# A change to a kernel

A Trainium2 kernel in raw Bass. Each change is traced through the code before it is run; then its result is given, and at the end why.

## The inputs

From the reference program:

~~~python
kernel_name = 'mk_gnn_preln_d4_gnn_r16_56ef97'
~~~

The reference program's inputs, by name, type and shape:

~~~text
x: float32 [3125, 128]
src: int32 [100000]
dst: int32 [100000]
edge_weight: float32 [100000]
L0_gnn_W_msg: float32 [2, 256, 256]
L0_gnn_b_msg: float32 [2, 256]
L0_gnn_W_ih: float32 [2, 384, 256]
L0_gnn_W_hh: float32 [2, 384, 128]
L0_gnn_b_ih: float32 [2, 384]
L0_gnn_b_hh: float32 [2, 384]
L1_gnn_W: float32 [128, 128]
L1_gnn_b: float32 [128]
L2_gnn_W_src: float32 [128, 128]
L2_gnn_b_src: float32 [128]
L2_gnn_W_dst: float32 [128, 128]
L2_gnn_b_dst: float32 [128]
L2_gnn_W_v: float32 [128, 128]
L2_gnn_b_v: float32 [128]
L3_gnn_W1: float32 [128, 128]
L3_gnn_b1: float32 [128]
L3_gnn_W_self: float32 [128, 128]
L3_gnn_W_neigh: float32 [128, 128]
L3_gnn_b_sage: float32 [128]
L3_gnn_W2: float32 [128, 128]
L3_gnn_b2: float32 [128]
~~~

## The kernel

This version passes the check below. Parts that the changes do not touch are left out, as marked.

~~~python
import concourse.bass as bass
from concourse import mybir
from contextlib import ExitStack
N = 3125
E = 100000
P = 128
F = 128
NBR = -(-N // P)
NB = 28
NG = NB // 4
TAIL = N - (NBR - 1) * P
TILE = 128
# ... lines 13 to 17 left out
EB = 7
TR = EB * P
FULL = E // TILE
# ... lines 21 to 24 left out
WIN = 256
NT = -(-E // TILE)
NW = NT // 2
NCH = 7
CW = 512
# ... lines 30 to 36 left out
NQ = NCH * len(GRP)
NTL = NCH * NBR
# ... lines 39 to 46 stand in the diff
    ctx = ExitStack()
    with ctx:
        def sb(name, shape, dt=f32):
            return ctx.enter_context(nc.sbuf_tensor(name, shape, dt))
        def sem(name):
            return ctx.enter_context(nc.semaphore(name))
        def dram(name, shape, dt=f32):
            return nc.dram_tensor(name, shape, dt).ap()
        cut_d = dram("cut_d", (TR * TILE,), bf16)
# ... lines 56 to 61 stand in the diff
        run_d = dram("run_d", (NC * CE + NB * P, F))
        run_z = run_d.rearrange("(p k e) f -> p k (e f)", p=P, e=7)
        frac_d = dram("frac_d", (NC * CE, 2 * F))
        X = sb("X", [P, NBR, F])
# ... lines 66 to 70 left out
        HT = HTx[:, 0:NB * P]
        AT = V[:, :, :].rearrange("p b c -> p (b c)")
        VT = sb("VT", [P, NB * P])
# ... lines 74 to 82 left out
        ident = sb("ident", [P, P])
        ones = sb("ones", [P, P])
        dst_i, src_i, w_t, dst_f = (VT[:, k * TR:(k + 1) * TR].rearrange("p (b e) -> p b e", e=TILE) for k in range(4))
        dst_i, src_i = dst_i.bitcast(i32), src_i.bitcast(i32)
        src_e = sb("src_e", [P, TR])
        head_e = sb("head_e", [P, TR])
        w_e = sb("w_e", [P, TR])
        prev_i = sb("prev_i", [P, EB], i32)
# ... lines 91 to 94 left out
        onesb = sb("onesb", [P, TILE], bf16)
# ... lines 96 to 104 left out
        gate_i = sb("gate_i", [1, 32], i32)
# ... lines 106 to 116 left out
        carry = HTx[0:1, 2 * TR:3 * TR + 1]
        cprev = sb("cprev", [P, EB])
        bmul = sb("bmul", [3, NBR * P])
        split3 = sb("split3", [P, NBR, F], bf16)
        iota_c = sb("iota_c", [P, CW])
# ... lines 122 to 131 stand in the diff
        ST = sb("ST", [P, 2, CE])
        OSF = sb("OSF", [P, 2, CT, 2 * F])
# ... lines 134 to 142 left out
        big = G[:, :, :, :].rearrange("p a b c -> p (a b c)")
# ... lines 144 to 153 left out
        lead = V[:, EB:2 * EB, :]
        head_t = V[:, 2 * EB:3 * EB, :]
        S_t = V[:, 3 * EB:4 * EB, :]
        m2 = M2[:, :, :, :].rearrange("p a b c -> p (a b c)")
        src_f, first_t = (m2[:, k * TR:(k + 1) * TR].rearrange("p (b e) -> p b e", e=TILE) for k in range(2))
# ... lines 159 to 169 stand in the diff
        degb = big[:, 0:NBR * P]
        dst_t, prev_t, col_t, tmp_t, sel = vf[:, 0:784], vf[:, 784:784 + 785], vf[:, 1570:1570 + 784], vf[:, 2356:2356 + 784], vf[:, 3140:3140 + P]
        pay = D01[:, :, :].rearrange("p a b -> p (a b)")[:, 0:4 * NW].rearrange("p (w k u) -> p w k u", k=2, u=2)
        mk = masks[:, :, :, :].rearrange("p a b c -> p (a b c)")
        xsp = mk[:, 0:3 * CW].rearrange("p (m k f) -> p m k f", m=3, f=F)
# ... lines 175 to 179 left out
        ring = [osf[:, 0:2048], osf[:, 2048:4096], ST[:, :, :].rearrange("p a b -> p (a b)").bitcast(bf16),
                mring[:, :, :].rearrange("p a b -> p (a b)")]
        PS = ctx.enter_context(nc.psum_tensor("PS", [P, 8, 512], f32))
# ... lines 183 to 189 left out
        prevld = sem("prevld")
        cst2 = sem("cst2")
        cst = sem("cst")
        pst = sem("pst")
        maskst = sem("maskst")
# ... lines 195 to 203 stand in the diff
        dnm = sem("dnm")
        degd = sem("degd")
# ... lines 206 to 265 left out
        filled = sem("filled")
        runz = sem("runz")
# ... lines 268 to 278 stand in the diff
        cnst = [sem(f"cnst{k}") for k in range(4)]
        cld = [sem(f"cld{k}") for k in range(4)]
# ... lines 281 to 292 left out
        BQ, B2 = 0, 384
        SZ = NBR * P * CW
# ... lines 295 to 303 stand in the diff
            for tile, name in ((src_i, "src"), (dst_i, "dst"), (w_t, "edge_weight")):
                nfull = FULL // P
                sp.dma_start(tile[:, 0:nfull, :], a[name][0:nfull * P * TILE].rearrange("(b p e) -> p b e", p=P, e=TILE)).then_inc(eld, 16)
                sp.dma_start(tile[0:FULL - nfull * P, nfull, :], a[name][nfull * P * TILE:FULL * TILE].rearrange("(p e) -> p e", e=TILE)).then_inc(eld, 16)
                sp.dma_start(tile[FULL - nfull * P:FULL - nfull * P + 1, nfull, 0:REST], a[name][FULL * TILE:E].rearrange("(o e) -> o e", o=1)).then_inc(eld, 16)
            def fill(j):
                sp.dma_start(adj_d[j * SZ:(j + 1) * SZ, :].rearrange("(p k c) u -> p k (c u)", p=P, c=CW),
                             rb[:, 0:2 * CW].unsqueeze(1).to_broadcast([P, NBR, 2 * CW])).then_inc(fsem[j], 16)
            sp.wait_ge(zeroed, 1)
            fill(ORDER[0])
# ... lines 314 to 319 stand in the diff
            sp.dma_start(cut_d.rearrange("(b p e) -> p b e", p=P, e=TILE), cut_t).then_inc(maskst, 16)
            sp.wait_ge(segm, 1)
            sp.dma_start(seg_d.rearrange("(b p e) -> p b e", p=P, e=TILE), seg_t).then_inc(segst, 16)
            sp.wait_ge(wsumd, 1)
            sp.dma_start(wsum_d.rearrange("(b p e) o -> p b (e o)", p=P, e=TILE), S_t).then_inc(wsumst, 16)
            for k in range(4):
                sp.dma_start(run_z[:, k * 29:(k + 1) * 29, :], rb[:, 0:896].unsqueeze(1).to_broadcast([P, 29, 896])).then_inc(runz, 16)
# ... lines 327 to 329 left out
            def cnt_load(q):
                j, (b0, nb) = ORDER[q // len(GRP)], GRP[q % len(GRP)]
                sp.dma_start(ring[q % 4][:, 0:nb * CW].rearrange("p (b c) -> p b c", c=CW), cnt_d[j, :, b0:b0 + nb, :]).then_inc(cld[q % 4], 16)
            def cnt_store(q):
                j, (b0, nb) = FIRST[q // len(GRP)], GRP[q % len(GRP)]
# ... lines 335 to 341 stand in the diff
                        j = FIRST[n // NBR]
                        sp.wait_ge(gdn, sp.value_load(gate_i[0:1, NSG + j:NSG + j + 1], min_val=1, max_val=NSG) if j < 6 else NSG)
# ... lines 344 to 364 left out
            def att_pass():
                sp.wait_ge(segst, 16)
                def load(h, c):
                    at = bass.ds(c * CE, CE)
                    sp.dma_start(GZ[:, h, :, :], run_d[at, :].rearrange("(k e) f -> e k f", e=TILE)).then_inc(gld[h], 16)
                    sp.dma_start(mring[:, h, :], cut_d[at].partition_broadcast(P)).then_inc(gld[h], 16)
                    sp.dma_start(sring[:, h, :], seg_d[at].partition_broadcast(P)).then_inc(gld[h], 16)
                def store(q, c):
                    sp.wait_ge(ev, c + 1)
                    sp.dma_start(frac_d[bass.ds(c * CE, CE), :].rearrange("(k e) f -> e k f", e=TILE), OSF[:, q, :, :]).then_inc(odma[q], 16)
                for h in range(R):
                    load(h, h)
                def body(i, first, last):
                    for h in range(R):
                        c = i * R + h
                        if not last:
                            sp.wait_ge(dif, c + 1)
                            load(h, c + R)
                        if not (first and h < 2):
                            store(h % 2, c - 2)
# ... lines 385 to 399 left out
            sp.wait_ge(tfg, 16 * EB)
# ... lines 401 to 410 left out
            sp.dma_start(out[0:(NBR - 1) * P, :].rearrange("(j p) f -> p j f", p=P), X[:, 0:NBR - 1, :]).then_inc(zsem, 16)
            sp.dma_start(out[(NBR - 1) * P:N, :], X[0:TAIL, NBR - 1, :]).then_inc(zsem, 16)
            sp.wait_ge(zsem, 32)
        @block.gpsimd
        def _(pool):
            pool.memset(ident[:, :], 0.0).then_inc(cst, 1)
# ... lines 417 to 419 left out
            pool.affine_select(out=nident[:, :], in_=nident[:, :], compare_op=ALU.not_equal, fill=-1.0, base=0,
                               pattern=[[-1, P]], channel_multiplier=1).then_inc(cst2, 1)
            pool.iota(nval_i[:, :], pattern=[[P, NB]], base=0, channel_multiplier=1).then_inc(cst, 1)
            pool.memset(sel, 0.0).then_inc(cst2, 1)
            pool.wait_ge(cst2, 3)
            pool.affine_select(out=sel, in_=sel, compare_op=ALU.not_equal, fill=1.0, base=1 - P,
                               pattern=[[0, P]], channel_multiplier=1).then_inc(cst2, 1)
            pool.iota(xcol_i.rearrange("p (w k) -> p w k", k=2), pattern=[[1, 392], [0, 2]], base=X0, channel_multiplier=0).then_inc(cst2, 1)
            pool.memset(tri[:, :], 1.0).then_inc(cst2, 1)
            pool.wait_ge(cst2, 6)
            pool.affine_select(out=tri[:, :], in_=tri[:, :], compare_op=ALU.is_gt, fill=0.0, base=0,
                               pattern=[[1, P]], channel_multiplier=-1).then_inc(cst2, 1)
            pool.iota(iota_c[:, :].bitcast(i32), pattern=[[1, CW]], base=0, channel_multiplier=0).then_inc(cst2, 1)
            pool.wait_ge(cst, 1)
            pool.affine_select(out=ident[:, :], in_=ident[:, :], compare_op=ALU.not_equal, fill=1.0, base=0,
# ... lines 435 to 454 stand in the diff
                pool.wait_ge(wsumst, 16)
                for j in range(NBR):
                    rows_of(wlast[:, j:j + 1], wsum_d, last_i[:, j:j + 1], wg)
            def att_pass():
                pool.wait_ge(mev, MEV_L2 + NG)
                for j in range(NBR):
                    pool.indirect_dma_start(run_d, bass.IndirectOffsetOnAxis(ap=head_i[:, j:j + 1], axis=0), V[:, j, :], None).then_inc(zsc, 16)
# ... lines 462 to 484 left out
        def _(pe):
# ... lines 486 to 501 left out
            for n, (tab, ready, b0) in enumerate(((src_f, srcd, 0), (w_t, srcd, 2), (dst_f, dstd, 4))):
                pe.wait_ge(ready, 1)
                for b in range(EB):
                    last = nc.tensor.transpose(PS[:, b0 + b // 4, (b % 4) * P:(b % 4 + 1) * P], tab[:, b, :], ident[:, :])
                last.then_inc(pst, 1)
            pe.wait_ge(cst2, 4)
# ... lines 508 to 540 stand in the diff
                if n >= 2:
                    pe.wait_ge(tre, n - 1)
# ... lines 543 to 566 left out
            for b in range(EB):
                last = nc.tensor.transpose(PS[:, 4 + b // 4, (b % 4) * P:(b % 4 + 1) * P], head_t[:, b, :], ident[:, :])
# ... lines 569 to 577 stand in the diff
                    if ci >= 2:
                        pe.wait_ge(aev0, ci - 1)
# ... lines 580 to 602 left out
                pe.wait_ge(fadd, NCH)
# ... lines 604 to 606 left out
                pe.wait_ge(aev0, NCH)
                pe.wait_ge(dgr, NCH)
# ... lines 609 to 612 left out
            def dense_pass(d, tile, after):
                f = {"n": 0}
                def fold(bank, w):
# ... lines 616 to 618 left out
                    pe.wait_ge(ohd, NCH * d + f["n"])
# ... lines 620 to 623 left out
                for ci, j in enumerate(ORDER):
                    bank = 6 if ci == 0 else 4 + ci % 2
                    if ci >= 3:
                        pe.wait_ge(aev, NCH * (d - 1) + AEV[ci - 2])
# ... lines 628 to 655 left out
            def att_pass():
# ... lines 657 to 682 left out
                def body(i, first, final):
                    for h in range(R):
                        c, q = i * R + h, h % 2
                        if not (final and h == R - 1):
                            front(i + (h + 1) // R, (h + 1) % R, c + 1, first and h < 1)
                        pe.wait_ge(gfront, GF * c + 1)
                        if q == 0:
                            pe.wait_ge(carried, i * (R // 2) + h // 2 + 1)
                        if not (first and h < 2):
                            pe.wait_ge(gback, GB * (c - 2) + GB)
                        nc.tensor.matmul(PS[:, 4 + q, :], ident[:, :], RB[:, q * CE:(q + 1) * CE], start=True, stop=False)
                        nc.tensor.matmul(PS[:, 4 + q, :], nident[:, :], RB[:, q * CE + 1:(q + 1) * CE + 1], start=False, stop=False)
                        nc.tensor.matmul(PS[:, q, :], nident[:, :], RB[:, q * CE + 1:(q + 1) * CE + 1], start=False, stop=True, skip_group_check=True)
                        nc.tensor.matmul(PS[:, 4 + q, :], identb[:, :], mring[:, h, :], start=False, stop=True).then_inc(dif, 1)
                        if not (final and h == R - 1):
                            lift(1 - q, c + 1)
                            values((h + 1) % R, c + 1, first and h < 1)
                        if not (first and h < 2):
                            turn_back(q, c - 2, first)
# ... lines 702 to 781 left out
            def scale(g):
# ... lines 783 to 805 left out
        def _(act):
            state = {"tr": 0, "mm": 0, "gr": 0}
            def take(dests):
                for d in dests:
                    n = state["tr"]
                    act.wait_ge(tr, n + 1)
                    nc.scalar.activation(d, PS[:, 4 + n % 2, 0:d.free_size()], ACT.Copy).then_inc(tre, 1)
# ... lines 813 to 819 left out
            def take_agg(d, cols, raw, after):
                raw()
                nc.scalar.activation(xcols[:, 0:NW], PS[:, 6, X0 - 6 * CW:X0 - 6 * CW + NW], ACT.Copy).then_inc(xev, 1)
                for n, ci in enumerate([1, 0, 2, 3, 4, 5, 6]):
                    j, bank = ORDER[ci], 6 if ci == 0 else 4 + ci % 2
                    act.wait_ge(acc, NCH * (d - 1) + n + 1)
                    nc.scalar.activation(cols[:, j * CW:j * CW + KB(j) * P], PS[:, bank, 0:KB(j) * P], ACT.Copy).then_inc(aev, 1)
# ... lines 827 to 831 left out
            def att_pass():
                def fifth(q, c, young):
# ... lines 834 to 836 left out
                    nc.scalar.activation(Ee[:, q, :], PS[:, q, :], ACT.Relu, scale=-0.8).then_inc(ge, 1)
# ... lines 838 to 844 left out
                def body(i, first, final):
                    for h in range(R):
                        c, q = i * R + h, h % 2
                        if not (final and h == R - 1):
                            fifth(1 - q, c + 1, first and h < 1)
                        act.wait_ge(dif, c + 1)
                        nc.scalar.activation(PS[:, 4 + q, :], PS[:, 4 + q, :], ACT.Exp)
                        if not (first and h < 2):
                            act.wait_ge(gback, GB * (c - 2) + GB)
                        nc.scalar.activation(D01[:, q, CE:2 * CE], PS[:, q, :], ACT.Exp).then_inc(gx, 1)
                        if first and h >= 2:
                            take_out(q, c - 2, None)
                        elif not first:
                            take_out(q, c - 2, i * 2 + h // 2 - 1)
# ... lines 859 to 865 left out
            for t in range(2):
# ... lines 867 to 870 left out
                act.dma_start(bmcol[:, t, :], a["L0_gnn_b_msg"][t].rearrange("(q p) -> p q", p=P), allow_slow_non_contiguous=True).then_inc(ldw, 16)
# ... lines 872 to 874 left out
            for k, n in enumerate(("L1_gnn_W", "L3_gnn_W1", "L3_gnn_W_self", "L3_gnn_W_neigh", "L3_gnn_W2")):
                act.dma_start(WD[:, k, :], a[n]).then_inc(ldw, 16)
            act.dma_start(brow[0:1, B2:B2 + P], a["L3_gnn_b2"].rearrange("(o f) -> o f", o=1)).then_inc(ldw, 16)
            act.dma_start(bcol[:, 0:1], a["L3_gnn_b1"].rearrange("(f o) -> f o", o=1)).then_inc(ldw, 16)
# ... lines 879 to 891 stand in the diff
                act.dma_start(bgate[2:3, t, 0:256], a["L0_gnn_b_hh"][t:t + 1, 0:256]).then_inc(ldb, 16)
# ... lines 893 to 910 stand in the diff
                act.wait_ge(pwt, t + 1)
                for half in range(2):
                    nc.scalar.activation(US[:, t, half, :], PS[:, 6 + half, 0:384], ACT.Copy)
# ... lines 914 to 920 stand in the diff
                    act.wait_ge(gdone, (ci + 1) * len(GRP))
                    if ci == NCH - 1:
                        nc.scalar.activation(xcols[:, 0:NW], PS[:, s, X0 - 6 * CW:X0 - 6 * CW + NW], ACT.Copy)
                        nc.scalar.activation(xdeg[:, 0:NW], PS[:, 2 + s, X0 - 6 * CW:X0 - 6 * CW + NW], ACT.Copy).then_inc(xev, 1)
                    n = slice(j * CW, j * CW + KB(j) * P)
                    nc.scalar.activation(AT[:, n], PS[:, s, 0:KB(j) * P], ACT.Copy)
                    real = min(KB(j) * P, N - j * CW)
                    nc.scalar.activation(VT[:, j * CW:j * CW + real], PS[:, 2 + s, 0:real], ACT.Copy).then_inc(aev0, 1)
                for j in range(NCH):
                    act.wait_ge(fadd, j + 1)
                    n = slice(j * CW, j * CW + KB(j) * P)
                    nc.scalar.activation(bmul[0:1, n], degb[0:1, n], ACT.Copy).then_inc(dgr, 1)
            for r in range(2):
                if r:
                    take(groups(HT))
                def gates(g):
# ... lines 937 to 942 left out
                    nc.scalar.activation(omz.rearrange("p (k c) -> p k c", c=P)[:, n, :], PS[:, n, 128:256], ACT.Sigmoid, scale=-1.0).then_inc(gact, 1)
# ... lines 944 to 966 left out
            for g in range(NG):
# ... lines 968 to 972 left out
                nc.scalar.activation(V[:, 4 * g:4 * g + n, :], PS[:, 0:n, 256:384], ACT.Copy).then_inc(mev, 1)
# ... lines 974 to 977 left out
            for g in range(NG):
                act.wait_ge(mm, state["mm"] + 1)
                nc.scalar.activation(groups(VT)[g], PS[:, 6 + g % 2, 0:KB(g) * P], ACT.Relu, bias=bcol[:, 0:1]).then_inc(mev, 1)
# ... lines 981 to 983 left out
            for g in range(NG):
                act.wait_ge(mm, state["mm"] + 1)
                nc.scalar.activation(groups(HT)[g], PS[:, 6 + g % 2, 0:KB(g) * P], ACT.Relu, bias=bcol[:, 1:2]).then_inc(mev, 1)
                state["mm"] += 1
            for g in range(NG):
                act.wait_ge(mm, state["mm"] + 1)
                nc.scalar.activation(H[:, 4 * g:4 * g + KB(g), :], PS[:, 6 + g % 2, 0:KB(g) * P].rearrange("p (k c) -> p k c", c=P), ACT.Relu).then_inc(mev, 1)
                state["mm"] += 1
        @block.vector
        def _(dve):
            chain = {"n": 0}
            def step(ins):
                chain["n"] += 1
                ins.then_inc(nstep, 1)
                dve.wait_ge(nstep, chain["n"])
# ... lines 999 to 1003 left out
            v.memset(w_t[:, :, :], 0.0).then_inc(cleared, 4)
            v.memset(RB[:, :], 0.0).then_inc(zeroed, 1)
            v.memset(bgate[:, :, :], 0.0)
            v.memset(X[:, NBR - 1:NBR, :], 0.0).then_inc(cleared, 4)
# ... lines 1008 to 1012 left out
            step(v.memset(prev_t[:, 0:1], -1.0))
            dve.wait_ge(cst2, 8)
# ... lines 1015 to 1022 stand in the diff
            dve.wait_ge(cst, 4)
# ... lines 1024 to 1037 stand in the diff
            step(v.tensor_tensor(pairs(tmp_t), pairs(dst_t), pairs(prev_t[:, 0:784])[:, :, 0:1].to_broadcast([P, 392, 2]), ALU.is_equal))
            step(v.tensor_tensor(col_t, col_t, tmp_t, ALU.mult))
            step(v.tensor_tensor(col_t, col_t, dst_t, ALU.add))
            step(v.tensor_scalar(col_t, col_t, float(PADC), None, ALU.min))
            step(v.tensor_copy(tmp_t.bitcast(i32), col_t))
# ... lines 1043 to 1050 stand in the diff
            step(v.tensor_scalar(gate_i[:, 0:NSG], gate_i[:, 0:NSG], 9, None, ALU.logical_shift_right))
            step(v.tensor_copy(gate_f[:, 0:NSG], gate_i[:, 0:NSG]))
            step(v.tensor_scalar(gate_f[:, 0:NSG], gate_f[:, 0:NSG], 2.0, float(NCH), ALU.add, ALU.min))
            step(v.tensor_copy(gate_i[:, 0:NSG], gate_f[:, 0:NSG]))
# ... lines 1055 to 1057 left out
            v.tensor_copy(gate_i[:, NSG:NSG + 6], gate_f[:, NSG:NSG + 6]).then_inc(gated, 1)
            def bc(t):
                return t[:, 0:NBR].unsqueeze(2).to_broadcast([P, NBR, F])
            def layernorm(n):
# ... lines 1062 to 1065 left out
                step(v.tensor_tensor(h, c, c, ALU.mult))
                step(v.tensor_reduce(tmpn[:, 0:NBR], h, AX.X, ALU.add))
                v.tensor_scalar(tmpn[:, 0:NBR], tmpn[:, 0:NBR], 1.0 / F, EPS, ALU.mult, ALU.add).then_inc(lnv, 1)
                dve.wait_ge(lns, n)
# ... lines 1070 to 1101 stand in the diff
            step(v.tensor_tensor(keep_t[:, :, 0], dst_f[:, :, 0], prev_f[:, :], ALU.is_equal))
            v.tensor_scalar(cut_t, keep_t, BIG, -BIG, ALU.mult, ALU.add).then_inc(cutd, 1)
            for b in range(EB):
                v.tensor_tensor_scan(P_t[:, b, :], keep_t[:, b, :], w_t[:, b, :], 0.0, ALU.mult, ALU.add)
# ... lines 1106 to 1116 left out
            v.tensor_scalar(head_t, head_t, -1.0, None, ALU.add).then_inc(segm, 1)
# ... lines 1118 to 1121 left out
            v.tensor_tensor_scan(carry[:, 1:TR + 1], tails[:, 1, :], tails[:, 0, :], 0.0, ALU.mult, ALU.add).then_inc(carryd, 1)
            dve.wait_ge(pst, 6)
            step(v.tensor_copy(cprev[:, :], PS[:, 6, 0:EB]))
            for b in range(EB):
                last = v.scalar_tensor_tensor(S_t[:, b, :], lead[:, b, :], cprev[:, b:b + 1], P_t[:, b, :], ALU.mult, ALU.add)
            last.then_inc(wsumd, 1)
            dve.wait_ge(hdld, 64)
# ... lines 1129 to 1141 left out
            def split(h, scratch):
# ... lines 1143 to 1146 left out
                dve.sem_inc(hsr, 1)
# ... lines 1148 to 1151 left out
            def split_extras(d, bank):
# ... lines 1153 to 1157 left out
                v.tensor_tensor(x[2], xcols, x[1], ALU.subtract).then_inc(xrd, 1)
            def first_pass():
# ... lines 1160 to 1164 left out
                for n in range(NCH + 1):
# ... lines 1166 to 1169 left out
                    if n >= 1:
# ... lines 1171 to 1176 left out
                        v.tensor_tensor(VT[:, c], degb[:, c], HT[:, c], ALU.mult).then_inc(fadd, 1)
# ... lines 1178 to 1217 left out
            def unzip(ci):
                for b in range(NBR):
# ... lines 1220 to 1225 left out
                    v.tensor_copy(ring[q % 4][:, (b % 4) * CW:(b % 4 + 1) * CW], pairs[:, :, 3]).then_inc(cvt, 1)
            def att_pass():
# ... lines 1228 to 1230 left out
                dve.sem_inc(gstaged, 1)
# ... lines 1232 to 1235 left out
                def heads(i, h, c):
                    dve.wait_ge(gld[h], 48 * i + 48)
                    v.tensor_tensor(HM[:, h % 2, :].rearrange("p (k e) -> p k e", e=TILE),
                                    sring[:, h, :].rearrange("p (k e) -> p k e", e=TILE),
                                    head_e[:, bass.ds(c * CT, CT)].unsqueeze(2).to_broadcast([P, CT, TILE]),
                                    ALU.is_equal).then_inc(hm, 1)
                def weighted(h, c):
# ... lines 1243 to 1245 left out
                    v.tensor_tensor(NV[:, q, :], D01[:, q, CE:2 * CE], PS[:, 6 + q, :], ALU.mult).then_inc(gback, 1)
                def denominator(h, c, young, chunk0):
# ... lines 1248 to 1252 left out
                    v.tensor_tensor_scan(DN[:, q, :], PS[:, 4 + q, :], D01[:, q, CE:2 * CE], DN[:, 1 - q, CE - 1:CE], ALU.mult, ALU.add).then_inc(gback, 1)
                def numerator(h, c):
                    q = h % 2
                    dve.wait_ge(gback, GB * c + 1)
                    v.tensor_tensor_scan(ST[:, q, :], PS[:, 4 + q, :], NV[:, q, :], ST[:, 1 - q, CE - 1:CE], ALU.mult, ALU.add).then_inc(gback, 1)
                def body(i, first, final):
                    for h in range(R):
                        c, q, hb = i * R + h, h % 2, (h - 1) % R
                        has_back = not (first and h < 1)
                        dve.wait_ge(leaky, c + 1)
                        e0 = q * CE
                        if q == 0:
                            if not (first and h == 0):
                                dve.wait_ge(dif, c)
                            v.tensor_copy(RB[:, 0:1], RB[:, 2 * CE:2 * CE + 1]).then_inc(carried, 1)
                            dve.wait_ge(carried, i * (R // 2) + h // 2 + 1)
                        v.tensor_tensor_scan(RB[:, e0 + 1:e0 + CE + 1], mring[:, h, :], PS[:, q, :], RB[:, e0:e0 + 1], ALU.add, ALU.max).then_inc(gfront, 1)
                        if has_back:
                            weighted(hb, c - 1)
                        if has_back:
                            denominator(hb, c - 1, first and h < 3, first and h < 2)
                        if not (final and h >= 2):
                            heads(i + (h + 2) // R, (h + 2) % R, c + 2)
                        if has_back:
                            numerator(hb, c - 1)
# ... lines 1278 to 1287 left out
            dve.wait_ge(h_ready, 1)
            dve.wait_ge(maskst, 16)
# ... lines 1290 to 1296 stand in the diff
                    split(H[:, 0:NBR, :], V[:, 0:NBR, :])
                    dve.wait_ge(tre, TRE_R1)
                    v.tensor_tensor(VT[:, 0:NBR * P], degb, HT[:, 0:NBR * P], ALU.mult).then_inc(vtd, 1)
                def gates(g):
# ... lines 1301 to 1307 left out
                    v.tensor_tensor(cd, cd, PS[:, 0:KB(g), 256:384], ALU.add).then_inc(gdve, 1)
# ... lines 1309 to 1312 left out
                    v.tensor_tensor(H[:, kk, :], H[:, kk, :], tn, ALU.add).then_inc(gdve, 1)
                    st["gr"] += 1
                if r == 0:
# ... lines 1316 to 1319 left out
                    dve.sem_inc(h_ready, 1)
# ... lines 1321 to 1354 left out
            def scale(g):
                n = st["inv"]
                dve.wait_ge(inv, n + 1)
                dve.wait_ge(aev, NCH * 2 + AEV[ORDER.index(g)])
                c = slice(g * 512, g * 512 + KB(g) * P)
                v.tensor_tensor(AT[:, c], AT[:, c], PS[:, n % 2, 0:KB(g) * P], ALU.mult).then_inc(scl, 1)
# ... lines 1361 to 1363 left out
            v.tensor_tensor(X[:, r_, :], X[:, r_, :], H[:, r_, :], ALU.add).then_inc(osem, 1)
# ... lines 1365 to 1389 left out
~~~

## The check

Each version is built for the chip and then run in the instruction-level simulator with its race detector on. The run must end, and the outputs must be finite and agree with the reference within bounds. A version can fail by a data race, a semaphore race, a deadlock, NaN or inf, wrong values, a read of memory that it has not written, or a refusal by the build. The simulator fills memory that was never written with NaN and refuses most reads of bytes that still belong to an earlier tile.

## Change 1, to the kernel above

~~~diff
--- before.py
+++ after.py
@@ -39,8 +39,9 @@
 ADJ = NBR * P * MC
 GW = 17
 NSG = NW // GW
-WA = 132
-KR = 4
+NP = -(-NW // 2)
+PA = 66
+PC = 512
 def build(nc, a, out):
     f32, bf16, i32 = mybir.dt.float32, mybir.dt.bfloat16, mybir.dt.int32
     ALU, ACT, AX = mybir.AluOpType, mybir.ActivationFunctionType, mybir.AxisListType
@@ -56,6 +57,7 @@
         wsum_d = dram("wsum_d", (TR * TILE, 1))
         adj_d = dram("adj_d", (ADJ + NT * TILE, 2))
         cnt_d = dram("cnt_d", (NCH, P, NBR, CW), bf16)
+        row_d = dram("row_d", (3, 2, TR * TILE), bf16)
         tab_sv = dram("tab_sv", (NBR * P, 2 * F))
         tab_d = dram("tab_d", (NBR * P, F))
         seg_d = dram("seg_d", (TR * TILE,), bf16)
@@ -122,10 +124,7 @@
         hd_i = sb("hd_i", [P, 4], i32)
         hd = sb("hd", [P, 4])
         hdj = sb("hdj", [P, NCH, 4])
-        place = sb("place", [P, NW, 2], i32)
-        kst = sb("kst", [P, KR, 2])
-        wst = sb("wst", [P, KR, 2, 4], bf16)
-        dup = sb("dup", [P, 2, 2])
+        place = sb("place", [P, NT], i32)
         tri = sb("tri", [P, P])
         G = sb("G", [P, R, CT, 2 * F])
         mring = sb("mring", [P, R, CE], bf16)
@@ -159,11 +158,13 @@
         src_n = src_e[:, :].bitcast(i32)
         halves = AH[:, :, :].bitcast(bf16)
         split1, split2 = halves[:, :, 0:F], halves[:, :, F:2 * F]
-        off_f = big[:, 0:NT]
-        spare = big[:, 784:784 + NT]
-        wsp = big[:, 1568:1568 + 2 * NT].bitcast(bf16).rearrange("p (t c) -> p t c", c=4)
-        eqs = big[:, 3136:3136 + 512].bitcast(bf16).rearrange("p (s k e) -> p s k e", s=2, k=2)
-        eqt = big[:, 3648:3648 + 256].bitcast(bf16).rearrange("p (s k e) -> p s k e", s=2, k=2)
+        off_f = big[:, 0:TR]
+        noff = big[:, TR:2 * TR]
+        junk = big[:, 2 * TR:2 * TR + 256].bitcast(bf16).rearrange("p (s c) -> p s c", s=2)
+        wrow = big[:, 2048:2048 + 2 * PC].rearrange("p (s c) -> p s c", s=2)
+        apart = big[:, 3072:3072 + 2 * WIN].rearrange("p (s c) -> p s c", s=2)
+        pieces = HT[:, 0:3 * TR].bitcast(bf16).rearrange("p (m k c) -> p m k c", m=3, k=2)
+        rest = HT[:, 3 * TR:4 * TR]
         adj = big[:, 0:4 * 2 * CW].rearrange("p (s c u) -> p s c u", s=4, u=2)
         resid = big[:, 0:NBR * F].rearrange("p (b f) -> p b f", f=F)
         onehot = m2.bitcast(bf16).rearrange("p (s k c) -> p s k c", s=2, c=CW)
@@ -195,9 +196,16 @@
         gated = sem("gated")
         fsem = [sem(f"fsem{j}") for j in range(NCH)]
         opened = sem("opened")
-        sgr = [sem(f"sgr{k}") for k in range(2)]
+        sgr = [[sem(f"sgr{h}{k}") for k in range(2)] for h in range(2)]
         gdn = sem("gdn")
-        kstd = sem("kstd")
+        rowt = sem("rowt")
+        rowsd = sem("rowsd")
+        rowst = sem("rowst")
+        rld = [sem(f"rld{k}") for k in range(4)]
+        wcopy = sem("wcopy")
+        far = sem("far")
+        counted = sem("counted")
+        summed = sem("summed")
         fold0 = sem("fold0")
         fadd = sem("fadd")
         dgr = sem("dgr")
@@ -268,11 +276,6 @@
         hdld = sem("hdld")
         prep2 = sem("prep2")
         keyed = sem("keyed")
-        eqd = sem("eqd")
-        ddm = sem("ddm")
-        payd = sem("payd")
-        dupd = sem("dupd")
-        spr = sem("spr")
         tld = [sem(f"tld{k}") for k in range(4)]
         cvt = sem("cvt")
         tdone = sem("tdone")
@@ -295,9 +298,6 @@
         adj_v = adj_d[0:ADJ, :].rearrange("(j r c) u -> j r c u", j=NCH, c=CW)
         def KB(g):
             return min(4, NBR - 4 * g)
-        def over(start, stop, body):
-            for w0 in range(start, stop, KR):
-                body(w0, min(KR, stop - w0), w0 + KR < stop)
         @block.sync
         def _(sp):
             sp.wait_ge(cleared, 4)
@@ -314,6 +314,14 @@
             for k, j in enumerate(ORDER):
                 if k + 1 < NCH:
                     fill(ORDER[k + 1])
+                if k + 2 == NCH:
+                    ends = a["dst"][0:(NW - 1) * WIN].rearrange("(w e) -> w e", e=WIN)
+                    for i, (p0, w0, n) in enumerate(((1, 0, 127), (0, 127, 128), (0, 255, 128), (0, 383, NW - 1 - 383))):
+                        sp.dma_start(hd_i[p0:p0 + n, i:i + 1], ends[w0:w0 + n, WIN - 1:WIN], allow_slow_non_contiguous=True).then_inc(hdld, 16)
+                    ends = a["dst"][0:FULL * TILE].rearrange("(t e) -> t e", e=TILE)
+                    sp.dma_start(prev_i[1:P, 0:1], ends[0:P - 1, TILE - 1:TILE], allow_slow_non_contiguous=True).then_inc(prevld, 16)
+                    sp.dma_start(prev_i[:, 1:EB - 1], ends[P - 1:(EB - 1) * P - 1, TILE - 1:TILE].rearrange("(b p) o -> p (b o)", p=P), allow_slow_non_contiguous=True).then_inc(prevld, 16)
+                    sp.dma_start(prev_i[0:FULL - (EB - 1) * P + 1, EB - 1:EB], ends[(EB - 1) * P - 1:FULL, TILE - 1:TILE], allow_slow_non_contiguous=True).then_inc(prevld, 16)
                 sp.wait_ge(fsem[j], 16)
                 sp.sem_inc(filled, 1)
             sp.wait_ge(cutd, 1)
@@ -335,7 +343,8 @@
                 sp.wait_ge(cvt, (q // len(GRP)) * NBR + b0 + nb)
                 sp.dma_start(cnt_d[j, :, b0:b0 + nb, :], ring[q % 4][:, 0:nb * CW].rearrange("p (b c) -> p b c", c=CW)).then_inc(cnst[q % 4], 16)
             def unzip_pass():
-                sp.wait_ge(payd, NW)
+                sp.wait_ge(summed, NP)
+                sp.wait_ge(counted, NP)
                 q = 0
                 for n in range(NTL):
                     if n % NBR == 0:
@@ -435,20 +444,29 @@
                                pattern=[[-1, P]], channel_multiplier=1).then_inc(cst, 1)
             def rows_of(dest, table, idx, done):
                 pool.indirect_dma_start(dest, None, table, bass.IndirectOffsetOnAxis(ap=idx, axis=0)).then_inc(done, 16)
-            pool.iota(spare.bitcast(i32), pattern=[[TILE, NT]], base=ADJ, channel_multiplier=1).then_inc(spr, 1)
             def scatter():
+                def issue(k, g, w):
+                    pool.indirect_dma_start(adj_d, bass.IndirectOffsetOnAxis(ap=place[:, 2 * w + k:2 * w + k + 1], axis=0), pay[:, w, k, :], None).then_inc(sgr[k][g % 2], 16)
+                def landed(k, g):
+                    pool.wait_ge(sgr[k][g % 2], 16 * GW * (g // 2 + 1))
                 pool.wait_ge(gated, 1)
-                for g in range(NSG):
-                    pool.wait_ge(filled, pool.value_load(gate_i[0:1, g:g + 1], min_val=1, max_val=NCH))
-                    pool.sem_inc(opened, 1)
-                    for w in range(g * GW, (g + 1) * GW):
-                        pool.wait_ge(payd, w + 1)
-                        for k in range(2):
-                            pool.indirect_dma_start(adj_d, bass.IndirectOffsetOnAxis(ap=place[:, w, k:k + 1], axis=0), pay[:, w, k, :], None).then_inc(sgr[g % 2], 16)
+                for g in range(NSG + 1):
+                    if g < NSG:
+                        pool.wait_ge(filled, pool.value_load(gate_i[0:1, g:g + 1], min_val=1, max_val=NCH))
+                        pool.sem_inc(opened, 1)
+                        for w in range(g * GW, (g + 1) * GW):
+                            if w % 2 == 0 or w == g * GW:
+                                pool.wait_ge(summed, w // 2 + 1)
+                                pool.wait_ge(counted, w // 2 + 1)
+                            issue(0, g, w)
                     if g >= 1:
-                        pool.wait_ge(sgr[(g - 1) % 2], 16 * 2 * GW * ((g - 1) // 2 + 1))
+                        landed(0, g - 1)
+                        for w in range((g - 1) * GW, g * GW):
+                            issue(1, g - 1, w)
+                    if g >= 2:
+                        landed(1, g - 2)
                         pool.sem_inc(gdn, 1)
-                pool.wait_ge(sgr[(NSG - 1) % 2], 16 * 2 * GW * ((NSG - 1) // 2 + 1))
+                landed(1, NSG - 1)
                 pool.sem_inc(gdn, 1)
             def last_sums():
                 pool.wait_ge(lasts, 1)
@@ -508,33 +526,21 @@
             pe.wait_ge(prep2, 1)
             nc.tensor.matmul(PS[:, 6, 0:512], sel, dst_t[:, 0:512], start=True, stop=True)
             nc.tensor.matmul(PS[:, 7, 0:272], sel, dst_t[:, 512:784], start=True, stop=True).then_inc(pst, 1)
+            pe.wait_ge(prep2, 2)
+            for b in range(EB):
+                last = nc.tensor.transpose(PS[:, 4 + b // 4, (b % 4) * P:(b % 4 + 1) * P], off_f[:, b * P:(b + 1) * P], ident[:, :])
+            last.then_inc(rowt, 1)
             def merge(start, stop):
-                def keys(w, r):
-                    pe.wait_ge(kstd, w + 1)
-                    if not (isinstance(w, int) and w < 2):
-                        pe.wait_ge(eqd, w - 1)
+                for j in range(start, stop):
+                    g, s = j // 2, j % 2
+                    if s == 0:
+                        pe.wait_ge(rld[g % 4], 16 * (g // 4 + 1))
+                    if j >= 2:
+                        pe.wait_ge(summed, j - 1)
                     for k in range(2):
-                        last = nc.tensor.matmul(PS[:, r % 2, k * P:(k + 1) * P], kst[:, r, k:k + 1].to_broadcast([P, P]), ident[:, :], start=True, stop=True)
+                        last = nc.tensor.matmul(PS[:, 2 * k + s, :], onesb[0:3, :], ring[g % 4][0:3, (2 * k + s) * PC:(2 * k + s + 1) * PC], start=True, stop=True)
                     last.then_inc(keyed, 1)
-                def sums(w, r):
-                    s = r % 2
-                    pe.wait_ge(eqd, w + 1)
-                    if not (isinstance(w, int) and w < 2):
-                        pe.wait_ge(payd, w - 1)
-                    for k in range(2):
-                        for m in range(2):
-                            nc.tensor.matmul(PS[:, 2 + s, k * 4:(k + 1) * 4], eqs[:, s, m, k * P:(k + 1) * P], wst[:, r, m, :], start=m == 0, stop=m == 1)
-                    nc.tensor.matmul(PS[:, 2 + s, 8:9], eqt[:, s, 0, :], wst[:, r, 0, 3:4], start=True, stop=True)
-                    nc.tensor.matmul(PS[:, 2 + s, 9:10], eqs[:, s, 0, P:2 * P], wst[:, r, 0, 3:4], start=True, stop=False)
-                    nc.tensor.matmul(PS[:, 2 + s, 9:10], eqt[:, s, 1, :], wst[:, r, 0, 3:4], start=False, stop=True).then_inc(ddm, 1)
-                def body(w0, count, follow):
-                    for r in range(count):
-                        if follow or r + 1 < count:
-                            keys(w0 + r + 1, (r + 1) % KR)
-                        sums(w0 + r, r)
-                keys(start, 0)
-                over(start, stop, body)
-            merge(0, WA)
+            merge(0, PA)
             pe.wait_ge(ldw, 16 * 23)
             for g in range(8):
                 n = state["tr"]
@@ -569,9 +575,10 @@
             last.then_inc(pst, 1)
             pe.wait_ge(hsr, 1)
             turn_nodes(lambda b: H[:, b, :])
-            merge(WA, NW)
+            merge(PA, NP)
             def first_pass():
-                pe.wait_ge(payd, NW)
+                pe.wait_ge(summed, NP)
+                pe.wait_ge(counted, NP)
                 pe.wait_ge(tre, state["tr"])
                 for ci in range(NCH):
                     s = ci % 2
@@ -879,13 +886,6 @@
             act.dma_start(bcol[:, 1:2], a["L3_gnn_b_sage"].rearrange("(f o) -> f o", o=1)).then_inc(ldw, 16)
             act.dma_start(b1bc[:, :], a["L1_gnn_b"].partition_broadcast(P)).then_inc(ldw, 16)
             act.wait_ge(cleared, 4)
-            ends = a["dst"][0:(NW - 1) * WIN].rearrange("(w e) -> w e", e=WIN)
-            for k, (p0, w0, n) in enumerate(((1, 0, 127), (0, 127, 128), (0, 255, 128), (0, 383, NW - 1 - 383))):
-                act.dma_start(hd_i[p0:p0 + n, k:k + 1], ends[w0:w0 + n, WIN - 1:WIN], allow_slow_non_contiguous=True).then_inc(hdld, 16)
-            ends = a["dst"][0:FULL * TILE].rearrange("(t e) -> t e", e=TILE)
-            act.dma_start(prev_i[1:P, 0:1], ends[0:P - 1, TILE - 1:TILE], allow_slow_non_contiguous=True).then_inc(prevld, 16)
-            act.dma_start(prev_i[:, 1:EB - 1], ends[P - 1:(EB - 1) * P - 1, TILE - 1:TILE].rearrange("(b p) o -> p (b o)", p=P), allow_slow_non_contiguous=True).then_inc(prevld, 16)
-            act.dma_start(prev_i[0:FULL - (EB - 1) * P + 1, EB - 1:EB], ends[(EB - 1) * P - 1:FULL, TILE - 1:TILE], allow_slow_non_contiguous=True).then_inc(prevld, 16)
             act.wait_ge(cleared, 8)
             for t in range(2):
                 act.dma_start(bgate[1:2, t, 0:384], a["L0_gnn_b_ih"][t:t + 1, :]).then_inc(ldb, 16)
@@ -893,18 +893,31 @@
                 act.dma_start(bgate[2:3, t, 384:512], a["L0_gnn_b_hh"][t:t + 1, 256:384]).then_inc(ldb, 16)
             act.dma_start(X[:, 0:NBR - 1, :], a["x"][0:(NBR - 1) * P, :].rearrange("(j p) f -> p j f", p=P)).then_inc(xld, 16)
             act.dma_start(X[0:TAIL, NBR - 1, :], a["x"][(NBR - 1) * P:N, :]).then_inc(xld, 16)
+            def row_load(g):
+                act.dma_start(ring[g % 4][0:3, :].rearrange("m (k c) -> m k c", k=2), row_d[:, :, g * 2 * PC:(g + 1) * 2 * PC]).then_inc(rld[g % 4], 16)
             def merge(start, stop):
-                def stage(w, r):
-                    if not (isinstance(w, int) and w < KR):
-                        act.wait_ge(payd, w - KR + 1)
-                    nc.scalar.activation(kst[:, r, :], off_f[:, bass.ds(2 * w, 2)], ACT.Copy)
-                    nc.scalar.activation(wst[:, r, :, :], wsp[:, bass.ds(2 * w, 2), :], ACT.Copy).then_inc(kstd, 1)
-                def body(w0, count, follow):
-                    for r in range(count):
-                        stage(w0 + r, r)
-                over(start, stop, body)
-            act.wait_ge(prep2, 2)
-            merge(0, WA)
+                for j in range(start, stop):
+                    s, ws = j % 2, range(2 * j, min(2 * j + 2, NW))
+                    act.wait_ge(keyed, j + 1)
+                    if j >= 2:
+                        act.wait_ge(summed, j - 1)
+                    nc.scalar.activation(wrow[:, s, :], PS[:, 2 + s, :], ACT.Copy).then_inc(wcopy, 1)
+                    for w in ws:
+                        nc.scalar.activation(apart[:, w % 2, :], PS[:, s, w % 2 * WIN:(w % 2 + 1) * WIN], ACT.Abs, bias=noff[:, 2 * w:2 * w + 1]).then_inc(far, 1)
+                    for w in ws:
+                        act.wait_ge(far, w + 1)
+                        last = nc.scalar.activation(apart[:, w % 2, :], apart[:, w % 2, :], ACT.Relu, bias=1.0, scale=-1.0, accum_out=pay[:, w, 0, 1:2])
+                    last.then_inc(counted, 1)
+                    if s == 1 and j // 2 + 4 < -(-NP // 2):
+                        row_load(j // 2 + 4)
+            act.wait_ge(rowsd, 1)
+            for m in range(3):
+                for k in range(2):
+                    act.dma_start(row_d[m, k, :].rearrange("(b p e) -> p b e", p=P, e=TILE), pieces[:, m, k, :].rearrange("p (b e) -> p b e", e=TILE)).then_inc(rowst, 16)
+            act.wait_ge(rowst, 96)
+            for g in range(4):
+                row_load(g)
+            merge(0, PA)
             take([wt[:, g * 512:min((g + 1) * 512, NWB * P)] for g in range(8)])
             act.wait_ge(ldb, 96)
             for t in range(2):
@@ -914,7 +927,7 @@
                 nc.scalar.activation(bgate[0:1, t, 0:384], PS[0:1, 4, 0:384], ACT.Copy).then_inc(cg, 1)
             ln_sqrt(1)
             take(groups(HT))
-            merge(WA, NW)
+            merge(PA, NP)
             def first_pass():
                 for ci, j in enumerate(FIRST):
                     s = ci % 2
@@ -1015,8 +1028,6 @@
             step(v.tensor_copy(iota_c[:, :], iota_c[:, :].bitcast(i32)))
             step(v.tensor_copy(col_t, xcol_i))
             step(v.tensor_copy(nval[:, :], nval_i[:, :]))
-            dve.wait_ge(spr, 1)
-            step(v.tensor_copy(spare, spare.bitcast(i32)))
             dve.wait_ge(eld, 16 * 9)
             v.tensor_copy(dst_f[:, :, :], dst_i[:, :, :]).then_inc(dstd, 1)
             v.tensor_copy(src_f, src_i[:, :, :]).then_inc(srcd, 1)
@@ -1024,14 +1035,13 @@
             dve.wait_ge(pst, 3)
             pv = PS[:, :, :].rearrange("p b c -> p (b c)")
             v.tensor_copy(dst_t, pv[:, 2048:2048 + 784]).then_inc(prep2, 1)
-            v.tensor_copy(src_e[:, :], pv[:, 0:TR])
-            step(v.tensor_copy(w_e[:, :], pv[:, 1024:1024 + TR]))
+            step(v.tensor_copy(src_e[:, :], pv[:, 0:TR]))
             step(v.tensor_tensor(col_t, col_t, dst_t, ALU.subtract))
-            step(v.tensor_copy(wsp[:, :, 0], w_e[:, 0:NT]))
-            step(v.tensor_tensor(w_e[:, 0:NT], w_e[:, 0:NT], wsp[:, :, 0], ALU.subtract))
-            step(v.tensor_copy(wsp[:, :, 1], w_e[:, 0:NT]))
-            v.tensor_tensor(wsp[:, :, 2], w_e[:, 0:NT], wsp[:, :, 1], ALU.subtract)
-            v.memset(wsp[:, :, 3], 1.0)
+            def parts(k, x):
+                step(v.tensor_copy(pieces[:, 0, k, :], x))
+                step(v.tensor_tensor(rest, x, pieces[:, 0, k, :], ALU.subtract))
+                step(v.tensor_copy(pieces[:, 1, k, :], rest))
+                return v.tensor_tensor(pieces[:, 2, k, :], rest, pieces[:, 1, k, :], ALU.subtract)
             dve.wait_ge(pst, 4)
             step(v.tensor_copy(prev_t[:, 1:785], pv[:, 3072:3072 + 784]))
             pairs = lambda t: t.rearrange("p (w k) -> p w k", k=2)
@@ -1043,8 +1053,14 @@
             step(v.tensor_scalar(tmp_t.bitcast(i32), tmp_t.bitcast(i32), 9, None, ALU.logical_shift_right))
             step(v.tensor_copy(tmp_t, tmp_t.bitcast(i32)))
             step(v.scalar_tensor_tensor(col_t, tmp_t, float((NBR * P - 1) * CW), col_t, ALU.mult, ALU.add))
-            step(v.scalar_tensor_tensor(off_f, src_e[:, 0:NT], float(CW), col_t[:, 0:NT], ALU.mult, ALU.add))
-            v.tensor_tensor(spare, spare, off_f, ALU.subtract).then_inc(prep2, 1)
+            v.memset(off_f[:, NT:TR], 0.0)
+            step(v.scalar_tensor_tensor(off_f[:, 0:NT], src_e[:, 0:NT], float(CW), col_t[:, 0:NT], ALU.mult, ALU.add))
+            dve.sem_inc(prep2, 1)
+            step(v.tensor_copy(place[:, :], off_f[:, 0:NT]))
+            step(v.tensor_scalar(noff, off_f, -1.0, None, ALU.mult))
+            step(parts(1, w_t.rearrange("p b e -> p (b e)")))
+            dve.wait_ge(rowt, 1)
+            parts(0, pv[:, 2048:2048 + TR]).then_inc(rowsd, 1)
             firsts = dst_t[0:1, 0:2 * GW * NSG].rearrange("p (g t) -> p g t", t=2 * GW)[:, :, 0]
             lasts_t = prev_t[0:1, 1:1 + 2 * GW * NSG].rearrange("p (g t) -> p g t", t=2 * GW)[:, :, 2 * GW - 1]
             step(v.tensor_copy(gate_i[:, 0:NSG], lasts_t))
@@ -1070,32 +1086,18 @@
                 step(v.reciprocal(rstd[:, 0:NBR], rstd[:, 0:NBR]))
                 v.scalar_tensor_tensor(h, c, 0.0, bc(rstd), ALU.max, ALU.mult).then_inc(h_ready, 1)
             def merge(start, stop):
-                def equal(w, r):
-                    s = r % 2
-                    dve.wait_ge(keyed, w + 1)
-                    if not (isinstance(w, int) and w < 2):
-                        dve.wait_ge(ddm, w - 1)
-                    for m in range(2):
-                        v.scalar_tensor_tensor(eqt[:, s, m, :], PS[:, s, m * P:(m + 1) * P], kst[:, r, m:m + 1], tri[:, :], ALU.is_equal, ALU.mult)
-                        last = v.tensor_scalar(eqs[:, s, m, :], PS[:, s, 0:WIN], kst[:, r, m:m + 1], None, ALU.is_equal)
-                    last.then_inc(eqd, 1)
-                def payload(w, r):
-                    s = r % 2
-                    dve.wait_ge(ddm, w + 1)
-                    sums = PS[:, 2 + s, 0:8].rearrange("p (k c) -> p k c", c=4)
-                    v.scalar_tensor_tensor(dup[:, s, :], PS[:, 2 + s, 8:10], 1.0, spare[:, bass.ds(2 * w, 2)], ALU.min, ALU.mult).then_inc(dupd, 1)
-                    v.tensor_reduce(pay[:, bass.ds(w, 1), :, 0].rearrange("p w k -> p (w k)"), sums[:, :, 0:3], AX.X, ALU.add)
-                    v.tensor_copy(pay[:, bass.ds(w, 1), :, 1].rearrange("p w k -> p (w k)"), sums[:, :, 3])
-                    dve.wait_ge(dupd, w + 1)
-                    v.tensor_tensor(place[:, bass.ds(w, 1), :].rearrange("p w k -> p (w k)"), dup[:, s, :], kst[:, r, :], ALU.add).then_inc(payd, 1)
-                def body(w0, count, follow):
-                    for r in range(count):
-                        if follow or r + 1 < count:
-                            equal(w0 + r + 1, (r + 1) % KR)
-                        payload(w0 + r, r)
-                equal(start, 0)
-                over(start, stop, body)
-            merge(0, WA)
+                for j in range(start, stop):
+                    s = j % 2
+                    dve.wait_ge(keyed, j + 1)
+                    dve.wait_ge(wcopy, j + 1)
+                    dve.wait_ge(far, min(2 * j + 2, NW))
+                    for w in range(2 * j, min(2 * j + 2, NW)):
+                        c = slice(w % 2 * WIN, (w % 2 + 1) * WIN)
+                        for k in range(2):
+                            v.scalar_tensor_tensor(junk[:, k, :], PS[:, s, c], off_f[:, 2 * w + k:2 * w + k + 1], wrow[:, s, c], ALU.is_equal, ALU.mult, accum_out=pay[:, w, k, 0:1])
+                        last = v.tensor_scalar(junk[:, 0, :], PS[:, s, c], off_f[:, 2 * w + 1:2 * w + 2], 0.0, ALU.is_equal, ALU.add, accum_out=pay[:, w, 1, 1:2])
+                    last.then_inc(summed, 1)
+            merge(0, PA)
             dve.wait_ge(prevld, 48)
             step(v.tensor_copy(prev_f[:, :], prev_i[:, :]))
             v.tensor_tensor(keep_t[:, :, 1:TILE], dst_f[:, :, 1:TILE], dst_f[:, :, 0:TILE - 1], ALU.is_equal)
@@ -1290,7 +1292,7 @@
             dve.wait_ge(segst, 16)
             dve.wait_ge(wsumst, 16)
             split(H[:, 0:NBR, :], V[:, 0:NBR, :])
-            merge(WA, NW)
+            merge(PA, NP)
             for r in range(2):
                 if r:
                     dve.wait_ge(h_ready, 2)
~~~

### Trace

1. Hunks in order.
- Constants: WA and KR go; NP=196, PA=66, PC=512 arrive.
- DRAM: `row_d` (3,2,114688) bf16.
- SBUF: `place` becomes [P,782] i32; `kst`, `wst`, `dup` go.
- Views: `off_f`, `noff`, `junk`, `wrow`, `apart` on `big`; `pieces`, `rest` on `HT`.
- Semaphores: `sgr` becomes 2x2; rowt, rowsd, rowst, rld[4], wcopy, far, counted, summed are new; kstd, eqd, ddm, payd, dupd, spr go. `over` goes.
- SP: the `hd_i` and `prev_i` loads move in; unzip waits on summed and counted.
- Pool: two-phase scatter. PE: transposes of `off_f`, and a new merge on banks 0-3. first_pass waits on both counters.
- ACT: row stores, row loads, merge. DVE: preparation and merge.

2. Views. `big` has 4·4·256=4096 columns (`adj` takes 0:4·2·512). off_f is 0:896, noff 896:1792, junk 1792:2048 (256 fp32 = 512 bf16 = 2·256), wrow 2048:3072, apart 3072:3584: disjoint. `pieces` is 2688 fp32 = 5376 bf16 = 3·2·896, and `rest` is HT 2688:3584, ending at NB·P=3584. SBUF shrinks. Semaphores grow by 13−6=7; the total cannot be formed from the print.

3. Moved loads. Does SP lack a wait that ACT had? ACT waited `cleared` 4, and SP opens with `sp.wait_ge(cleared, 4)`. The `k + 2 == NCH` branch runs once, at k=5, giving hdld 4·16=64 and prevld 3·16=48, which match the DVE waits. The inner index is `i`, so `k` and `j` survive for `fsem[j]`.

4. DVE preparation. `src_e` is copied from banks 0-1. `off_f[:, NT:TR]` is set to 0 and the rest written by a `step`, whose wait precedes `dve.sem_inc(prep2, 1)`. The memset sits earlier on the same FIFO engine. PE waits prep2 2, so DVE has finished reading banks 0,1,4,5,6,7. Seven [128,128] transposes fill bank 4 (4 blocks) and bank 5 (3 blocks), and DVE reads `pv[:, 2048:2944]` after rowt. Transposing back gives [p,(b e)], the order used by "(b p e) -> p b e". Each `parts` stage is stepped before it is read again; the last one increments rowsd.

5. Is anything removed from preparation still needed? spare, wsp and `w_e` fed only the old merge on the printed lines, and the spr wait and increment leave together. `w_e` remains allocated; unseen uses of it cannot be judged. `parts(1, w_t)` reads w_t after the eld wait.

6. Exactness. Offsets stay near 3200·3584=11.47M, below 2^24. Three bf16 pieces carry 24 bits, and the K=3 matmul with `onesb[0:3]` adds them into fp32, so equality with `off_f` holds. Abs takes in+noff, an exact integer difference; Relu(1−d) is 1 at d=0 and otherwise 0, so its accumulator is a count.

7. Row traffic. ACT waits rowsd, makes 6 stores, waits rowst 96, then loads. A load gives [3,2,1024]; column (2k+s)·512 is table k (0 offsets, 1 weights), half s. Slots hold 2048 bf16. The last group is 97, columns 99328:100352, inside 114688 and stored. At j=1 ACT has waited keyed 2, so PE is done with group 0 before load 4 refills slot 0; PE then waits rld[0] 32. At j=65 load 36 goes out; at j=187 load 97 (93+4) is the last.

8. Merge banks. j=0: PE writes bank 0 (offsets) and bank 2 (weights). ACT copies bank 2, reads bank 0 by two Abs, far=2. DVE waits keyed 1, wcopy 1, far 2 and then reads bank 0. Could ACT and DVE meet in bank 0? Only Abs touches it from ACT, and far covers both windows. j=2: PE waits summed 1, and DVE's pair 0 followed wcopy and far, so all readers of banks 0 and 2 are done. j=66: PE waits summed 65, covering pair 64. j=195: ws is {390}, far 391=min(392,391), keyed 196.

9. Reuse of scratch. wrow[s] for j=2 waits summed 1. `apart` is touched only by ACT; the Relu waits far w+1 before reading the Abs result, and the next pair's Abs follows on the same strict FIFO. `junk` is write-only on DVE.

10. Operands. DVE takes one PSUM input, an SBUF fp32 `wrow`, and an fp32 [P,1] scalar; `pay` is fp32. `junk` is bf16, but the accumulator goes to fp32. Does accum_out of the scalar_tensor_tensor sum, or fold by mult? The Trainium skill does not say; left open. ACT's immediate scale and bias and its accumulator output are all described by the skill's ScalarE page.

11. `pay` coverage. (w,0,0), (w,1,0) and (w,1,1) come from DVE; (w,0,1) from ACT. Pool waits both counters at w//2+1, also at an odd group start such as w=17 (value 9). At w=390 both waits are 196.

12. Duplicates now write their true place. Does a repeated index in one DMA lose data? The skill's DMA page says one writer's row stays, but every duplicate holds the same whole-window sum and count. k=0 and k=1 of one window are ordered by `landed(0, g - 1)` before `issue(1, g - 1, w)`. Different windows differ: a column continued from the previous window goes to its own extra column.

13. Scatter counts. sgr[0][0]: group 0 reaches 272 and is waited at g=1, before group 2 issues at g=2. sgr[1][0]: group 0 issues at g=1 and is waited at g=2; group 2 issues at g=3. gdn gets 22 increments at g=2..23 and one after, 23=NSG. Completion of both phases precedes each increment.

14. Aliases after the split. `carry` overlies pieces (HT 1792:2689), but DVE writes it after merge(0, PA), whose keyed wait descends from rowst 96. ACT's `take(groups(HT))` also follows that wait. `big` is reused after summed and counted 196 by SP and PE. Slots hold groups 33-36 between the two merges; whether a left-out view of OSF, ST or mring is written then is not printed.

15. Cycles. PE's rowt needs prep2; DVE needs rowt; ACT needs rowsd; PE needs rld: a chain. Merge halves sit at the same places on all three engines, 66 pairs=132 windows as before.

16. Weighing: no printed line leads to a failure. The riskiest new access is Pool's scatter of unmerged duplicate addresses, closed by equal payloads within a DMA and by `landed(0, g - 1)` between phases. What remains open is the accumulator's fold and unseen aliases of the ring slots. The forecast is a pass.

Verdict before the run: it passes the check (chance of passing: 72 in 100).

### Result

The version failed with a data race.

~~~text
RaceCondition: Single-core race (core 0)
WRITE(G) without proper synchronization with prior op WRITE(G) which is DVE instruction #57, but this WRITE is only synchronized with DVE instructions through #55.
Prior Instruction I-14894 : DVE TensorScalarPtr wait:S[far]>=2 out=[dt.bfloat16@G_set+3584:[[8192, 128], [1, 256]], dt.float32@D01_set:[[2048, 128], [1, 1]]] in=[dt.float32@PS_set:[[4096, 128], [1, 256]], dt.float32@G_set:[[4096, 128], [1, 1]], dt.float32@G_set+2048:[[4096, 128], [1, 256]]] op0=AluOpType.is_equal reverse0=False op1=AluOpType.mult reverse1=False apply_transpose=False is_tensor_scalar_addr=False is_scalar_tensor_tensor=True is_tensor_tensor_scan=False negate_second_output=False 
Current Instruction I-14896 : DVE TensorScalarPtr out=[dt.bfloat16@G_set+3584:[[8192, 128], [1, 256]], dt.float32@D01_set+3:[[2048, 128], [1, 1]]] in=[dt.float32@PS_set:[[4096, 128], [1, 256]], dt.float32@G_set+1:[[4096, 128], [1, 1]], 0] op0=AluOpType.is_equal reverse0=False op1=AluOpType.add reverse1=False apply_transpose=False is_tensor_scalar_addr=False is_scalar_tensor_tensor=False is_tensor_tensor_scan=False negate_second_output=False 
~~~

## Trying a fix

The message sets two DVE writes of `junk[:, 0, :]` against each other. Prior I-14894, DVE #57, is the `k` = 0 `scalar_tensor_tensor`, whose output is `G_set+3584`, 1792 fp32 columns in. Current I-14896 is the `tensor_scalar` with its accumulator at `D01_set+3`, `pay[:, 0, 1, 1:2]`. It is ordered only through #55, since the last wait, `far` >= 2, precedes #57. The change's new DVE `merge` reuses both slots without a DVE completion wait; the next window repeats this. Step 9 called `junk` write-only, which does not order two writes. `apart` has the same slip: ACT's `far` waits cover the Abs, but nothing covers a Relu before the next pair's Abs overwrites its slot. Completion waits before each reuse are needed; two finite slots cannot avoid them.

~~~diff
--- before.py
+++ after.py
@@ -903,4 +903,6 @@
                         act.wait_ge(summed, j - 1)
                     nc.scalar.activation(wrow[:, s, :], PS[:, 2 + s, :], ACT.Copy).then_inc(wcopy, 1)
+                    if j >= 1:
+                        act.wait_ge(counted, j)
                     for w in ws:
                         nc.scalar.activation(apart[:, w % 2, :], PS[:, s, w % 2 * WIN:(w % 2 + 1) * WIN], ACT.Abs, bias=noff[:, 2 * w:2 * w + 1]).then_inc(far, 1)
@@ -1095,7 +1097,8 @@
                         c = slice(w % 2 * WIN, (w % 2 + 1) * WIN)
                         for k in range(2):
-                            v.scalar_tensor_tensor(junk[:, k, :], PS[:, s, c], off_f[:, 2 * w + k:2 * w + k + 1], wrow[:, s, c], ALU.is_equal, ALU.mult, accum_out=pay[:, w, k, 0:1])
-                        last = v.tensor_scalar(junk[:, 0, :], PS[:, s, c], off_f[:, 2 * w + 1:2 * w + 2], 0.0, ALU.is_equal, ALU.add, accum_out=pay[:, w, 1, 1:2])
-                    last.then_inc(summed, 1)
+                            last = v.scalar_tensor_tensor(junk[:, k, :], PS[:, s, c], off_f[:, 2 * w + k:2 * w + k + 1], wrow[:, s, c], ALU.is_equal, ALU.mult, accum_out=pay[:, w, k, 0:1])
+                        step(last)
+                        step(v.tensor_scalar(junk[:, 0, :], PS[:, s, c], off_f[:, 2 * w + 1:2 * w + 2], 0.0, ALU.is_equal, ALU.add, accum_out=pay[:, w, 1, 1:2]))
+                    dve.sem_inc(summed, 1)
             merge(0, PA)
             dve.wait_ge(prevld, 48)
~~~

The step on the `k` = 1 write covers both sums before slot 0 is reused; the step on the count covers it before the next window. `summed` still rises once per pair, after completion. ACT's wait for `counted` = j is met by its own earlier Relu, so it adds no cycle. `nstep` gains 782. The open risks are the accumulator's fold, repeated scatter addresses and unseen aliases of the ring slots between the merges. Chance of passing: 71 in 100.

The patched version passed the check.

The pass confirms that completion waits on the two `junk` slots close the reported race; the patched version was not run on a chip. The patch cures it with real order. The `k` = 1 write and the count must now both complete before DVE goes on. The added `counted` wait for `apart` was never tested alone, so its need is not proven.

## Why change 1 failed

The rule that decides the case comes from the message: queue order does not order two DVE writes to the same bytes. A wait that descends from the earlier write's completion, or an explicit drain, has to stand between them.

Before the change the old `merge` had such waits. DVE waited `ddm` at `w - 1` before it wrote a slot of `eqs` and `eqt` again. PE raised `ddm` only after its wait for `eqd`, which DVE's last write of that slot's window had raised. The new loop's two slots go by `k`; slot 0 is written twice in one window, and no such wait stands between those writes.

On a chip this pair would do no harm by the code: nothing reads `junk`, and the accumulators go to different `pay` words. Only the checker objects.

The trace in hindsight. Step 9 went wrong: "`junk` is write-only on DVE." It assumed that unread scratch needs no order between its writes. The printed code gave the hint: `step` puts a semaphore wait even between consecutive DVE instructions elsewhere.

The same step closed `apart` with "the next pair's Abs follows on the same strict FIFO", taking issue order for completion. The message does not name that pair; by the same rule a report on it is likely, but no run showed one.

Step 10 left the accumulator's fold open; the patched version keeps the same operations and passes, so it was no fault in the check. The same holds for the repeated scatter addresses of step 12 and the ring slots of step 14. Step 16's "no printed line leads to a failure" was false, since both writes of `junk[:, 0, :]` are printed. The recounted numbers of steps 2, 7, 8 and 13 hold.

To carry over. When a change adds a scratch output that nobody reads, list every write to each slice in one loop trip and the next, and look, between any two on DVE, for a semaphore wait that descends from the earlier one's completion, directly or through another engine, or for an explicit drain; this checker does not accept queue order for it. The rule does not reach the accumulating matmuls on PE, which write one PSUM bank in queue order with no wait between them and pass.
